# A change to a kernel

A Trainium2 kernel in raw Bass. Each change is traced through the code before it is run; then its result is given, and at the end why.

## The inputs

The reference program's inputs, by name, type and shape:

~~~text
x: float32 [128, 64, 384]
adj: float32 [128, 64, 64]
L0_gnn_W_left: float32 [2, 384, 384]
L0_gnn_W_right: float32 [2, 384, 384]
L0_gnn_W_lin: float32 [2, 384, 384]
L0_gnn_b_lin: float32 [2, 384]
L0_gnn_ln_a: float32 [2, 384]
L0_gnn_ln_b: float32 [2, 384]
L1_gnn_Wl: float32 [2, 384, 384]
L1_gnn_bl: float32 [2, 384]
L1_gnn_Ws: float32 [2, 384, 384]
L1_gnn_bs: float32 [2, 384]
L1_gnn_Wr: float32 [2, 384, 384]
L1_gnn_br: float32 [2, 384]
L1_gnn_ln_w: float32 [2, 384]
L1_gnn_ln_b: float32 [2, 384]
~~~

## The kernel

This version passes the check below. Parts that the changes do not touch are left out, as marked.

~~~python
import numpy as np
import concourse.bass as bass
from concourse import mybir
from contextlib import ExitStack
F32 = mybir.dt.float32
F32R = mybir.dt.float32r
ALU = mybir.AluOpType
ACT = mybir.ActivationFunctionType
AX = mybir.AxisListType
GRAPHS, NODES, D = 128, 64, 384
LAYERS = 2
P = 128
# ... lines 13 to 24 left out
class Plan:
    def __init__(self, body, last, head, skips):
        self.jobs, self.body, self.last = len(body), body, last
        self.ahead = body.index(head[0]) if head else len(body)
        self.behind = len(body) - self.ahead - len(head)
        assert body[self.ahead:self.ahead + len(head)] == head
# ... lines 31 to 34 left out
        for which, steps in (("body", (body, body)), ("last", (body, last))):
# ... lines 36 to 47 left out
        which = "last" if isinstance(step, int) and step == STEPS - 1 else "body"
# ... lines 49 to 86 left out
def network0(nc, core, x, x_t, adj, adj_t, w_left, w_right, w_lin_t, b_lin, ln_a, ln_b, mid, out):
# ... lines 88 to 104 left out
    with ctx:
# ... lines 106 to 123 left out
        half, mhalf = core.half, sb("mhalf", [P, GT])
# ... lines 125 to 127 left out
        scratch, scratch2 = sb("scratch", [P, 8]), sb("scratch2", [P, 4, GT])
# ... lines 129 to 252 left out
        def _(pe):
# ... lines 254 to 256 left out
            pe.wait_ge(bank_full, jobs.ahead)
# ... lines 258 to 434 left out
        def _(pool):
# ... lines 436 to 440 left out
            pool.memset(scratch2[:, :, :], 0.0).then_inc(u_added, 2)
            pool.memset(mhalf[:, :], -0.5).then_inc(made, 1)
# ... lines 443 to 450 left out
            def carry_wait(k):
                pool.tensor_tensor(scratch2[:, k, :], half[:, :], half[:, :], ALU.mult)
# ... lines 453 to 455 left out
            def masks(it, g):
# ... lines 457 to 460 left out
                carry_wait(g)
# ... lines 462 to 471 left out
            def mask_exp(it, l, g):
                n = it * INST + (l * PAIR + g)
                for k in range(2):
                    pool.wait_ge(e_done, n * 2 + (k + 1))
                    pool.tensor_tensor(E[:, 2 * k:2 * k + 2, :], E[:, 2 * k:2 * k + 2, :], AT[g][:, 2 * k:2 * k + 2, :],
                                       ALU.mult).then_inc(p_done, 1)
# ... lines 478 to 489 left out
            def final_deviation(it, g):
                pool.wait_ge(var2_ready, it * PAIR + (g + 1))
                pool.tensor_tensor(RS[g][:, :], VE[:, :], mhalf[:, :], ALU.pow).then_inc(rs_ready, 1)
# ... lines 493 to 531 left out
        def _(dve):
# ... lines 533 to 541 left out
            dve.memset(scratch[:, 0:1], 0.0).then_inc(drained, CREDIT + jobs.ahead)
# ... lines 543 to 546 left out
            dve.memset(scratch[:, 5:6], 0.0).then_inc(bank_full, jobs.ahead)
# ... lines 548 to 575 left out
            def mask_scores(it, l, g, part):
# ... lines 577 to 581 left out
                for k in part:
                    dve.wait_ge(u_full, n * 2 + (k + 1))
                    dve.tensor_tensor(UM[k][:, :, :, :].rearrange("p t s i -> p (t s i)"), ubank[k][:, :],
                                      SM[g][:, 2 * k:2 * k + 2, :, :].rearrange("p t s i -> p (t s i)"),
                                      ALU.mult).then_inc(u_masked, 1)
# ... lines 587 to 590 left out
            def statistics(now, it, l, g):
                if l == 0:
                    dve.wait_ge(stored[g], it * 16 + 16)
                for t0 in range(0, GT, 2):
# ... lines 595 to 600 left out
                    for t in pair:
                        step(dve.tensor_scalar(WS[:, t:t + 1], ps[t][:, D:D + 1], 1e-10, 1e-3, ALU.add, ALU.mult))
# ... lines 603 to 608 left out
                    for t in pair:
# ... lines 610 to 613 left out
                        dve.scalar_tensor_tensor(O[g][:, t, :], ps[t][:, 0:D], MV[:, t, 0:1], gain[l],
                                                 ALU.subtract, ALU.mult).then_inc(drained, 1)
            def factors(now, it, l, g):
                dve.wait_ge(sd_ready, it * INST + (l * PAIR + g + 1))
                own(now, step(dve.scalar_tensor_tensor(FC[:, :], SD[:, :], float(np.sqrt(D / (D - 1.0))), WS[:, :], ALU.mult, ALU.add)))
                own(now, step(dve.reciprocal(FC[:, :], FC[:, :])))
                dve.wait_ge(drained, jobs.drained(("C", l, g, GT - 1), combined(it, l, g)))
            def scale(l, g, tiles):
                s = {}
                for t in tiles:
                    ins = dve.scalar_tensor_tensor(O[g][:, t, :], O[g][:, t, :], FC[:, t:t + 1], beta[l], ALU.mult, ALU.add)
# ... lines 625 to 639 left out
            def final_statistics(now, it, g, s):
# ... lines 641 to 647 left out
                dve.tensor_scalar(scratch[:, 2 + g:3 + g], FC[:, 0:1], 0.0, None, ALU.mult)
# ... lines 649 to 652 left out
            def minus_mean(it, g):
                dve.wait_ge(rs_ready, it * PAIR + (g + 1))
                dve.scalar_tensor_tensor(NB[g][:, :], MV2[:, :, 0], -1.0, RS[g][:, :], ALU.mult, ALU.mult).then_inc(nb_ready, 1)
# ... lines 656 to 726 left out
    def first_mean(dve):
        dve.wait_ge(rs_ready, GROUPS - 1)
        dve.scalar_tensor_tensor(NB[0][:, :], MV2[:, :, 0], -1.0, RS[0][:, :], ALU.mult, ALU.mult).then_inc(nb_ready, 1)
# ... lines 730 to 732 left out
    def last_statistics(dve, pair, done):
# ... lines 734 to 737 left out
        for t in pair:
            dve.tensor_scalar(WS[:, t:t + 1], ps[t][:, D:D + 1], 1e-10, 1e-3, ALU.add, ALU.mult).then_inc(f_done, 1)
# ... lines 740 to 742 left out
        for t in pair:
# ... lines 744 to 747 left out
            dve.scalar_tensor_tensor(O[1][:, t, :], ps[t][:, 0:D], MV[:, t, 0:1], gain[LAST[0]],
                                     ALU.subtract, ALU.mult).then_inc(drained, 1)
    def last_scale(dve, done):
        dve.wait_ge(sd_ready, STEPS * INST)
        dve.wait_ge(f_done, done)
        dve.scalar_tensor_tensor(FC[:, :], SD[:, :], float(np.sqrt(D / (D - 1.0))), WS[:, :], ALU.mult, ALU.add).then_inc(f_done, 1)
# ... lines 754 to 757 left out
        for t in range(GT):
            dve.scalar_tensor_tensor(O[1][:, t, :], O[1][:, t, :], FC[:, t:t + 1], beta[LAST[0]],
                                     ALU.mult, ALU.add).then_inc(f_done, 1)
# ... lines 761 to 764 left out
def network1(nc, core, carried_over, x, b_upper, b_self, b_lower, ln_w, ln_b, out):
# ... lines 766 to 783 left out
    with ctx:
# ... lines 785 to 808 left out
        mhalf = sb("mhalf", [P, GT])
# ... lines 810 to 813 left out
        scratch, scratch2 = sb("scratch", [P, 12]), sb("scratch2", [P, 4, GT])
# ... lines 815 to 821 left out
        em_done, es_done, dg_done, p_hi, p_lo = (
            sem(n) for n in ("em_done", "es_done", "dg_done", "p_hi", "p_lo"))
# ... lines 824 to 892 left out
        def _(pe):
            pe.wait_ge(bank_full, jobs.ahead)
# ... lines 895 to 946 left out
            def body(it, first=False, last=False):
                for k in range(INST):
                    l, g = divmod(k, PAIR)
                    ahead = (it + (k == INST - 1), *following(k))
# ... lines 951 to 959 left out
                    if following(k)[0]:
                        head(*ahead)
                    project(it, l, g, 3, (LOWER, SELF))
                    if on:
                        score_parts(*ahead)
                    combine(it, l, g, range(0, 1))
                    if on:
                        scores(*ahead)
# ... lines 968 to 979 left out
        def _(act):
# ... lines 981 to 1003 left out
                for t in range(GT):
                    for q in range(2):
                        own = slice(q * NODES, (q + 1) * NODES)
                        ins = act.activation(E[own, t, :], high[own, t, own], ACT.Exp, scale=TEMPER, bias=NT[own, t:t + 1],
                                             accum_out=Z[g][own, t:t + 1])
                ins.then_inc(z_done, 1)
            def deviations(it, l, g):
                act.wait_ge(nm_ready, it * INST + (l * PAIR + g + 1))
                for t in range(GT):
                    ins = act.activation(HS[:, t, :], O[g][:, t, :], ACT.Square, bias=NM[:, t:t + 1], scale=1.0,
                                         accum_out=VS[:, t:t + 1])
                ins.then_inc(dev_done, 1)
            def last_deviations(it, l, g):
                act.wait_ge(nm_ready, it * INST + (l * PAIR + g + 1))
                for t in range(GT):
                    act.activation(HS[:, t, :], O[g][:, t, :], ACT.Square, bias=NM[:, t:t + 1], scale=1.0,
                                   accum_out=VS[:, t:t + 1]).then_inc(sq_done, 1)
            def normalise_half(i, tiles):
                act.wait_ge(nb_half, i + 1)
                for t in tiles:
                    act.activation(O[1][:, t, :], O[1][:, t, :], ACT.Identity, bias=NB[1][:, t:t + 1],
                                   scale=RS[1][:, t:t + 1]).then_inc(o_half[i], 1)
            def split_r(it, l, g, t, which=(UPPER, LOWER)):
                for m in which:
                    act.wait_ge(drained, jobs.drained(("R", l, g, (t, m)), it))
                    act.activation(HL[0][:, m, t, 0:D], HB[:, (2 * t + m) % SLOTS, :], ACT.Copy).then_inc(hl_hi, 1)
            def split_p(it, l, g):
                pl, pg = divmod((l * PAIR + g - 1) % INST, PAIR)
                act.wait_ge(em_done, it * INST + (l * PAIR + g + 2))
                act.wait_ge(bank_full, jobs.done(("C", pl, pg, GT - 1), it - (l == 0 and g == 0)))
                act.activation(PR[0][:, :, :, :], EM[:, :, :, :], ACT.Copy).then_inc(p_hi, 1)
            def normalise(it, g):
                act.wait_ge(nb_ready, it * PAIR + (g + 2))
                for t in range(GT):
                    ins = act.activation(O[g][:, t, :], O[g][:, t, :], ACT.Identity, bias=NB[g][:, t:t + 1], scale=RS[g][:, t:t + 1])
                ins.then_inc(o_out, 1)
            def body(it, first=False, last=False):
                for k in range(INST):
                    l, g = divmod(k, PAIR)
                    ahead = (it + (k == INST - 1), *following(k))
                    on = not (last and k == INST - 1)
                    split_r(it, l, g, 0)
                    split_r(it, l, g, 1)
                    if k == 0 and first:
                        split_x(0, 1, first=True)
                    split_p(it, l, g)
                    split_r(it, l, g, 2)
                    split_r(it, l, g, 3, (UPPER,))
                    if following(k)[0]:
                        split_t(*ahead)
                    split_r(it, l, g, 3, (LOWER,))
                    if on:
                        copy_hlo(*ahead)
                    if k >= PAIR and not last:
                        split_x(it + 1, k - PAIR)
                    if on:
                        exps(*ahead)
                    if on:
                        deviations(it, l, g)
                    else:
                        last_deviations(it, l, g)
                    if k == 0:
                        normalise(it - 1, 1)
                    if k == INST - 1:
                        normalise(it, 0)
            split_x(0, 0, first=True)
            first_normalise(act)
            copy_hlo(0, 0, 0)
            exps(0, 0, 0)
            body(0, first=True)
            with act.Fori(1, STEPS - 1, 1) as it:
                body(it)
            body(STEPS - 1, last=True)
            normalise_half(0, HALVES[0])
            normalise_half(1, HALVES[1][0:1])
        @block.gpsimd
        def _(pool):
            pool.memset(scratch2[:, 0, :], 0.0).then_inc(p_lo, 1)
            pool.memset(scratch2[:, 1, :], 0.0).then_inc(es_done, 1)
            pool.memset(mhalf[:, :], -0.5).then_inc(made, 1)
# ... lines 1084 to 1091 stand in the diff
                pool.wait_ge(a_in[g], (it + 1) * 16)
                for m in (UPPER, LOWER, SELF):
                    ins = pool.tensor_tensor(AM[g][:, m], A[g][:, :, 0:NODES], SIDES[:, m], ALU.mult)
                ins.then_inc(a_free[g], 1)
            def make_sides():
                whole = MS[:, :, :, :].rearrange("p s t j -> p (s t j)").rearrange("p (m j) -> p m j", j=P)
                pool.memset(whole[:, 3, :], 1.0).then_inc(made, 1)
                pool.wait_ge(made, 2)
                for m, (op, sign) in ((UPPER, (ALU.is_gt, -1)), (LOWER, (ALU.is_gt, 1)), (SELF, (ALU.is_equal, 1))):
                    pool.affine_select(out=whole[:, m:m + 1, :], in_=whole[:, 3:4, :], compare_op=op, fill=0.0, base=0,
                                       pattern=[[0, 1], [-sign, P]], channel_multiplier=sign).then_inc(made, 1)
                pool.wait_ge(made, 5)
                for q in range(2):
                    own = slice(q * NODES, (q + 1) * NODES)
                    for t in range(GT):
                        pool.tensor_tensor(SIDES[own, :, t, :], whole[own, 0:3, own], whole[own, 0:3, own], ALU.mult).then_inc(made, 1)
                pool.wait_ge(made, 5 + 2 * GT)
            def split_x(it, g):
                for c in range(KC):
                    pool.wait_ge(ht_hi, (it * INST + g) * KC + (c + 1))
                    pool.tensor_tensor(HT[g][:, 1, c, :], XT[g][:, c, :], as_f32(HT[g][:, 0, c, :]), ALU.subtract).then_inc(xt_lo, 1)
            def split_r(it, l, g, t):
                n = it * INST + (l * PAIR + g)
                for m in (UPPER, LOWER):
# ... lines 1116 to 1127 stand in the diff
                pool.wait_ge(dg_done, n + 1)
                pool.tensor_tensor(ES[:, :, :], E[:, :, :], AM[g][:, 2], ALU.mult).then_inc(es_done, 1)
            def split_p(it, l, g):
                pool.wait_ge(p_hi, it * INST + (l * PAIR + g + 1))
                pool.tensor_tensor(PR[1][:, :, :, :].rearrange("p s t i -> p (s t i)"), EM[:, :, :, :].rearrange("p s t i -> p (s t i)"),
                                   as_f32(PR[0][:, :, :, :]).rearrange("p s t i -> p (s t i)"), ALU.subtract).then_inc(p_lo, 1)
            def deviation(it, l, g):
                pool.wait_ge(var_ready, it * INST + (l * PAIR + g + 1))
                pool.tensor_tensor(FC[:, :], VV[:, :], mhalf[:, :], ALU.pow).then_inc(sd_ready, 1)
            def final_deviation(it, g):
                pool.wait_ge(var2_ready, it * PAIR + (g + 2))
                pool.tensor_tensor(RS[g][:, :], VE[:, :], mhalf[:, :], ALU.pow).then_inc(rs_ready, 1)
            def body(it, first=False, last=False):
                for k in range(INST):
                    l, g = divmod(k, PAIR)
                    ahead = (it + (k == INST - 1), *following(k))
                    on = not (last and k == INST - 1)
                    split_r(it, l, g, 0)
                    split_r(it, l, g, 1)
                    if k == 0 and first:
                        split_x(0, 1)
                    split_p(it, l, g)
                    split_r(it, l, g, 2)
                    split_r(it, l, g, 3)
                    if k >= PAIR and not last:
                        split_x(it + 1, k - PAIR)
                    if k == 0:
                        final_deviation(it - 1, 1)
                    if k == INST - 1:
                        final_deviation(it, 0)
# ... lines 1158 to 1169 stand in the diff
            body(STEPS - 1, last=True)
            for i, tiles in enumerate(HALVES):
                own = slice(tiles.start, tiles.stop)
                pool.wait_ge(ve_half, i + 1)
                pool.tensor_tensor(RS[1][:, own], VE[:, own], mhalf[:, own], ALU.pow).then_inc(rs_half, 1)
        V_RESIDUAL = 4 * GT - 1
        V_STEPS = INST * (GT + 2) + PAIR * V_RESIDUAL
        @block.vector
        def _(dve):
            dve.memset(scratch[:, 2:3], 0.0).then_inc(stored[0], 16)
            dve.memset(scratch[:, 4:5], 0.0).then_inc(dg_done, 1)
            dve.memset(scratch[:, 8:9], 0.0).then_inc(v_done, GT + 1)
            dve.memset(scratch[:, 9:10], 0.0).then_inc(bank_full, jobs.ahead)
            dve.memset(as_f32(HLO[0:NODES, :, NODES:P]), CROSS)
            dve.memset(as_f32(HLO[NODES:P, :, 0:NODES]), CROSS).then_inc(cross_made, 1)
            count = [GT + 1]
            def step(ins):
                count[0] += 1
                ins.then_inc(v_done, 1)
                return count[0]
            def own(it, k):
                dve.wait_ge(v_done, it * V_STEPS + k)
            def full(name, it):
                dve.wait_ge(bank_full, jobs.done(name, it))
                return bank[jobs.bank_of[name]]
            def turn_x(it, g, first=False):
                m = it * PAIR + g
                dve.wait_ge(xb_in, m * (XB_DMAS * 16))
                if not first:
                    dve.wait_ge(xt_lo, (m - 1) * KC)
                for c in range(KC):
                    dve.transpose(XT[g][:, c, :], XB[:, c, :]).then_inc(xt_made, 1)
            def split_t(it, l, g):
                for c in range(KC):
                    ps = full(("T", l, g, c), it)
                    dve.wait_ge(ht_hi, (it * INST + (l * PAIR + g)) * KC + (c + 1))
                    hi, lo = as_f32(HT[g][:, 0, c, :]), HT[g][:, 1, c, :]
                    dve.scalar_tensor_tensor(lo, ps[:, :], 0.0, hi, ALU.max, ALU.subtract).then_inc(drained, 1)
            def maxima(it, l, g):
                n = it * INST + (l * PAIR + g)
                dve.wait_ge(u_full, n + 1)
                dve.tensor_reduce(MX[:, :], high, AX.X, ALU.max).then_inc(mx_done, 1)
                dve.wait_ge(mx_done, n + 1)
                dve.tensor_scalar(NT[:, :], MX[:, :], -TEMPER, None, ALU.mult).then_inc(bias_ready, 1)
            def add_bias(it, l, g, t, which=(UPPER, LOWER, SELF)):
                n = it * INST + (l * PAIR + g)
                for m in which:
                    ps = full(("R", l, g, (t, m)), it)
                    if m == SELF:
                        dst = HS[:, t, :]
                    else:
                        dve.wait_ge(hl_lo, n * (2 * GT) + (2 * t + m + 1))
                        dst = HB[:, (2 * t + m) % SLOTS, :]
                    dve.tensor_tensor(dst, ps[:, 0:D], bias[:, l, m], ALU.add).then_inc(drained, 1)
            def turn_masked(it, l, g):
                n = it * INST + (l * PAIR + g)
                dve.wait_ge(p_lo, n + 1)
                dve.wait_ge(ms_done, n + 1)
                turned = EM[:, :, :, :].rearrange("p s t i -> p (s t) i")
                rows = MS[:, :, :, :].rearrange("p s t j -> p (s t) j")
                for q in range(2):
                    first, second = (slice(q * NODES + a * HALF, q * NODES + (a + 1) * HALF) for a in range(2))
                    dve.transpose(turned[first, :, first], rows[first, :, 0:HALF])
                    dve.transpose(turned[second, :, second], rows[second, :, HALF:NODES])
                    dve.transpose(turned[second, 0:GT, first], rows[first, 0:GT, HALF:NODES])
                    ins = dve.transpose(turned[first, GT:2 * GT, second], rows[second, GT:2 * GT, 0:HALF])
                ins.then_inc(em_done, 1)
            def diagonal(it, l, g):
                dve.wait_ge(es_done, it * INST + (l * PAIR + g + 2))
                dve.tensor_reduce(DG[:, :], ES[:, :, :], AX.X, ALU.add).then_inc(dg_done, 1)
            def sums(it, l, g, between=lambda t: None):
                n = it * INST + (l * PAIR + g)
                dve.wait_ge(dg_done, n + 2)
                dve.wait_ge(drained, jobs.drained(("R", l, g, (GT - 1, SELF)), it))
                if l == 0:
                    dve.wait_ge(stored[g], it * 16 + 16)
                for t in range(GT):
                    ps = full(("C", l, g, t), it)
                    step(dve.tensor_scalar(SS[:, t:t + 1], ps[:, D:D + 1], DG[:, t:t + 1], None, ALU.add))
                    dve.scalar_tensor_tensor(O[g][:, t, :], HS[:, t, :], DG[:, t:t + 1], ps[:, 0:D],
                                             ALU.mult, ALU.add, accum_out=SM[:, t:t + 1]).then_inc(drained, 1)
                    between(t)
                dve.wait_ge(drained, jobs.drained(("C", l, g, GT - 1), it))
                dve.tensor_scalar(NM[:, :], SM[:, :], -1.0 / D, None, ALU.mult).then_inc(nm_ready, 1)
                dve.wait_ge(z_done, n + 1)
                dve.scalar_tensor_tensor(DEN[:, :], Z[g][:, :], 1e-10, SS[:, :], ALU.mult, ALU.add).then_inc(den_done, 1)
                dve.wait_ge(den_done, n + 1)
                step(dve.scalar_tensor_tensor(D2[:, :], DEN[:, :], 1e-12, DEN[:, :], ALU.mult, ALU.mult))
# ... lines 1258 to 1260 left out
            def add_variance(now):
                own(now, count[0])
                dve.scalar_tensor_tensor(VV[:, :], VS[:, :], 1.0 / D, D2[:, :], ALU.mult, ALU.add).then_inc(var_ready, 1)
            def centre(l, g, tiles):
                for t in tiles:
                    ins = dve.scalar_tensor_tensor(O[g][:, t, :], O[g][:, t, :], NM[:, t:t + 1], gain[:, l, :],
                                                   ALU.add, ALU.mult)
                if GT - 1 in tiles:
                    step(ins)
            def scale(now, it, l, g, tiles):
# ... lines 1271 to 1274 left out
                for t in tiles:
                    ins = dve.scalar_tensor_tensor(O[g][:, t, :], O[g][:, t, :], FC[:, t:t + 1], beta[:, l, :], ALU.mult, ALU.add)
# ... lines 1277 to 1294 left out
                if t == GT - 1:
                    dve.wait_ge(x_free[g], it + 1 + g)
                else:
                    own(now, s[t])
                s[t] = step(dve.bn_stats(ST2[:, t, :], O[g][:, t, :]))
            def final_statistics(now, it, g, s, tiles=range(GT)):
                for t in tiles:
                    tile_statistics(now, it, g, s, t)
                own(now, s[GT - 1])
                dve.tensor_scalar(scratch[:, 10 + g:11 + g], gain[:, 0, 0:1], 0.0, None, ALU.mult)
                for t in range(GT):
                    s[t] = step(dve.bn_aggr(MV2[:, t, :], ST2[:, t, :]))
                own(now, s[GT - 1])
                dve.tensor_scalar(VE[:, :], MV2[:, :, 1], 1e-5, None, ALU.add).then_inc(var2_ready, 1)
            def minus_mean(it, g):
                dve.wait_ge(rs_ready, it * PAIR + (g + 2))
                dve.scalar_tensor_tensor(NB[g][:, :], MV2[:, :, 0], -1.0, RS[g][:, :], ALU.mult, ALU.mult).then_inc(nb_ready, 1)
            def body(it, first=False, last=False):
                if not first:
                    count[0] = 0
                for k in range(INST):
                    l, g = divmod(k, PAIR)
                    ahead = (it + (k == INST - 1), *following(k))
                    on = not (last and k == INST - 1)
                    before, pl, pg = it if k else it - 1, *divmod((k - 1) % INST, PAIR)
                    ended = {}
                    some = k or not first
                    add_bias(it, l, g, 0, (UPPER, LOWER))
                    if some:
                        variance(it, before, pl, pg)
                        centre(pl, pg, range(0, 2))
                    add_bias(it, l, g, 0, (SELF,))
                    if some:
                        centre(pl, pg, range(2, GT))
                    else:
                        turn_x(0, 1, first=True)
                    add_bias(it, l, g, 1, (UPPER,))
                    if some:
                        ended.update(scale(it, before, pl, pg, range(0, 2)))
                    add_bias(it, l, g, 1, (LOWER,))
                    if some:
                        ended.update(scale(it, before, pl, pg, range(2, GT)))
                    add_bias(it, l, g, 1, (SELF,))
                    turn_masked(it, l, g)
                    if not some:
                        ended.update(carried)
                    elif ended:
                        residual(it, before, pg, range(GT - 1), ended)
                    add_bias(it, l, g, 2)
                    diagonal(it, l, g)
                    add_bias(it, l, g, 3, (UPPER,))
                    if following(k)[0]:
                        split_t(*ahead)
                    add_bias(it, l, g, 3, (LOWER, SELF))
                    if 0 < k < INST - 1 and not last:
                        turn_x(it + 1, k - 1)
                    if not some:
                        dve.wait_ge(c_in, 16 * (5 * LAYERS - 3))
                        dve.wait_ge(core.stored[0], core.all_stored)
                    if ended:
                        if some:
                            residual(it, before, pg, range(GT - 1, GT), ended)
                        if on:
                            final_statistics(it, before, 1 - g, ended)
                    if on:
                        maxima(*ahead)
                        if ended:
                            minus_mean(before, 1 - g)
                        sums(it, l, g)
                    else:
                        sums(it, l, g, between=lambda t: tile_statistics(it, before, pg, ended, t) if t < 2 else None)
                        final_statistics(it, before, pg, ended, range(2, GT))
                assert count[0] == V_STEPS, (count[0], V_STEPS)
            first_mean(dve)
            last_statistics(dve, (0, 1), 0)
            for c in range(KC):
                dve.wait_ge(ht_hi, c + 1)
                dve.tensor_tensor(HT[0][:, 1, c, :], spare[c][:, :], as_f32(HT[0][:, 0, c, :]), ALU.subtract).then_inc(xt_lo, 1)
            last_statistics(dve, (2, 3), 6)
            dve.memset(scratch[:, 0:1], 0.0).then_inc(drained, CREDIT + jobs.ahead)
            maxima(0, 0, 0)
            last_scale(dve, 11)
            dve.memset(EM[:, :, :, :], 0.0).then_inc(em_done, 1)
            carried = {}
            residual(0, -1, 1, range(GT), carried)
            dve.wait_ge(b_in, 16 * 3)
            body(0, first=True)
            with dve.Fori(1, STEPS - 1, 1) as it:
                body(it)
            body(STEPS - 1, last=True)
            last = LAYERS - 1, 1
            for t in range(GT):
                if t == GT - 1:
                    dve.wait_ge(sq_done, GT)
                    add_variance(STEPS - 1)
                    count[0] = 0
                else:
                    dve.wait_ge(sq_done, t + 1)
                centre(*last, range(t, t + 1))
            minus_mean(STEPS - 1, 0)
            def half_chain(i, tiles, s):
                s.update(scale(STEPS, STEPS - 1, *last, tiles))
                residual(STEPS, STEPS - 1, 1, tiles, s)
                for t in tiles:
                    tile_statistics(STEPS, STEPS - 1, 1, s, t)
                own(STEPS, s[tiles[-1]])
                for t in tiles:
                    s[t] = step(dve.bn_aggr(MV2[:, t, :], ST2[:, t, :]))
                own(STEPS, s[tiles[-1]])
                dve.tensor_scalar(VE[:, tiles.start:tiles.stop], MV2[:, tiles.start:tiles.stop, 1], 1e-5, None, ALU.add).then_inc(ve_half, 1)
            def half_mean(i, tiles):
                own = slice(tiles.start, tiles.stop)
                dve.wait_ge(rs_half, i + 1)
                dve.scalar_tensor_tensor(NB[1][:, own], MV2[:, own, 0], -1.0, RS[1][:, own], ALU.mult, ALU.mult).then_inc(nb_half, 1)
            s = {}
            half_chain(0, HALVES[0], s)
            half_mean(0, HALVES[0])
            half_chain(1, HALVES[1], s)
            half_mean(1, HALVES[1])
            dve.wait_ge(nb_half, 2)
            for t in HALVES[1][1:]:
                dve.tensor_scalar(O[1][:, t, :], O[1][:, t, :], RS[1][:, t:t + 1], NB[1][:, t:t + 1],
                                  ALU.mult, ALU.add).then_inc(o_half[1], 1)
NAMES = ["x", "adj", "L0_gnn_W_left", "L0_gnn_W_right", "L0_gnn_W_lin", "L0_gnn_b_lin", "L0_gnn_ln_a", "L0_gnn_ln_b",
         "L1_gnn_Wl", "L1_gnn_bl", "L1_gnn_Ws", "L1_gnn_bs", "L1_gnn_Wr", "L1_gnn_br", "L1_gnn_ln_w", "L1_gnn_ln_b"]
QUARTERED = ["L0_gnn_W_lin", "L0_gnn_b_lin", "L0_gnn_ln_a", "L0_gnn_ln_b"]
TURNED = ["L0_gnn_W_lin", "L1_gnn_Wl", "L1_gnn_Ws", "L1_gnn_Wr"]
def program(nc, a, mid, x1, out):
    with ExitStack() as ctx:
        core = Core(nc, ctx, (a["L1_gnn_Wl"], a["L1_gnn_Wr"], a["L1_gnn_Ws"]), a["adj"])
        carried_over = network0(nc, core, a["x"], a["x_t"], a["adj"], a["adj_t"], a["L0_gnn_W_left"], a["L0_gnn_W_right"], a["L0_gnn_W_lin"],
                 a["L0_gnn_b_lin"], a["L0_gnn_ln_a"], a["L0_gnn_ln_b"], mid, x1)
        network1(nc, core, carried_over, x1, a["L1_gnn_bl"], a["L1_gnn_bs"], a["L1_gnn_br"],
                 a["L1_gnn_ln_w"], a["L1_gnn_ln_b"], out)
def kernel(**inputs):
    import concourse.bacc as bacc
    from concourse.bass_utils import run_bass_kernel_spmd as run
    nc = bacc.Bacc("TRN2", target_bir_lowering=False, num_devices=1)
    arrays, aps = {}, {}
    rows = np.asarray(inputs["x"]).reshape(GROUPS, GT * P, KC, P)
    laid = {"x": np.asarray(inputs["x"]).reshape(GRAPHS * NODES, D),
            "x_t": rows.transpose(0, 3, 2, 1),
            "adj_t": np.asarray(inputs["adj"]).transpose(0, 2, 1)}
    for name in TURNED:
        laid[name] = np.asarray(inputs[name]).transpose(0, 2, 1)
    for name in QUARTERED:
        v = np.asarray(laid[name] if name in laid else inputs[name]).copy()
        v[0] = v[0].reshape(v.shape[1:-1] + (KC, P // 32, 32)).swapaxes(-3, -2).reshape(v.shape[1:])
        laid[name] = v
    for name in NAMES + ["x_t", "adj_t"]:
        v = np.ascontiguousarray(laid[name] if name in laid else inputs[name])
        arrays["in_" + name] = v
        aps[name] = nc.dram_tensor("in_" + name, v.shape, F32, kind="ExternalInput").ap()
    x1 = nc.dram_tensor("x1", (GRAPHS * NODES, D), F32, kind="Internal").ap()
    out = nc.dram_tensor("out", (GRAPHS * NODES, D), F32, kind="ExternalOutput").ap()
    mid = nc.dram_tensor("mid", (PAIR * GT * P, D), F32, kind="Internal").ap()
    program(nc, aps, mid, x1, out)
    r = run(nc, [arrays], core_ids=[0])
    return r.results[0]["out"].reshape(GRAPHS, NODES, D)
~~~

## The check

Each version is built for the chip and then run in the instruction-level simulator with its race detector on. The run must end, and the outputs must be finite and agree with the reference within bounds. A version can fail by a data race, a semaphore race, a deadlock, NaN or inf, wrong values, a read of memory that it has not written, or a refusal by the build. The simulator fills memory that was never written with NaN and refuses most reads of bytes that still belong to an earlier tile.

## Change 1, to the kernel above

~~~diff
--- before.py
+++ after.py
@@ -1084,8 +1084,6 @@
             pool.wait_ge(made, 1)
             pool.memset(as_f32(HL[1][:, :, :, D:HLW]), 0.0)
             pool.memset(as_f32(HL[0][:, :, :, D:HLW]), 1.0).then_inc(hl_lo, SLOTS)
-            def carry_wait(k):
-                pool.tensor_tensor(scratch2[:, k, :], mhalf[:, :], mhalf[:, :], ALU.mult)
             def masks(it, g):
                 if not (isinstance(it, int) and it == 0 and g == 0):
                     pool.wait_ge(es_done, it * INST + (PAIR + g + 2 - INST))
@@ -1116,12 +1114,13 @@
                     pool.wait_ge(hl_hi, n * (2 * GT) + (2 * t + m + 1))
                     pool.tensor_tensor(HL[1][:, m, t, 0:D], HB[:, (2 * t + m) % SLOTS, :], as_f32(HL[0][:, m, t, 0:D]),
                                        ALU.subtract).then_inc(hl_lo, 1)
-            def diagonal(it, l, g):
+            def masked(it, l, g, first=False):
                 n = it * INST + (l * PAIR + g)
                 if l == 0:
                     pool.wait_ge(a_free[g], it + 1)
                 pool.wait_ge(z_done, n + 1)
-                pool.wait_ge(em_done, n + 1)
+                if not first:
+                    pool.wait_ge(em_done, n + 1)
                 for side in (UPPER, LOWER):
                     ins = pool.tensor_tensor(MS[:, side], E[:, :, :], AM[g][:, side], ALU.mult)
                 ins.then_inc(ms_done, 1)
@@ -1158,12 +1157,12 @@
                     if on and following(k)[0] == 0:
                         masks(it + (k == INST - 1), following(k)[1])
                     if on:
-                        diagonal(*ahead)
+                        masked(*ahead)
                     deviation(it, l, g)
             make_sides()
             masks(0, 0)
             last_power(pool)
-            diagonal(0, 0, 0)
+            masked(0, 0, 0, first=True)
             body(0, first=True)
             with pool.Fori(1, STEPS - 1, 1) as it:
                 body(it)
~~~

### Trace

1. The hunks, in order.
   - Network1's Pool block loses the definition of `carry_wait`, which names `scratch2` and `mhalf`.
   - `diagonal` on Pool becomes `masked(it, l, g, first=False)`. With `first` set, `pool.wait_ge(em_done, n + 1)` is skipped before the writes of `MS`.
   - The call in Pool's `body` becomes `masked(*ahead)`, so the wait stays.
   - The opening call becomes `masked(0, 0, 0, first=True)`, which drops `em_done >= 1`.

2. Names. Does anything still call network1's `carry_wait`? The printed `masks`, `make_sides`, `split_r`, `masked` and `body` do not. Network0 has its own `carry_wait`, defined in its own Pool block. DVE's `diagonal` is a separate function in the vector block, and `diagonal(it, l, g)` there still resolves to it. The removed body was never issued from a printed line, so no instruction or increment goes with it. A call from `last_power` or a left-out line cannot be seen.

3. What `em_done` counts. `dve.memset(EM[:, :, :, :], 0.0).then_inc(em_done, 1)` gives 1. Each `turn_masked` adds one, so `turn_masked(n)` leaves n + 2. Pool's wait for n + 1 therefore means that `turn_masked(n - 1)` has finished reading `MS`. For n = 0 there is no such reader.

4. Is `MS` free for the first `masked`? `make_sides` used it through `whole`: memset, three `affine_select`, then eight reads into `SIDES`. The count of `made` is 1 for `mhalf`, 2 after the memset, 5 after the selects, and 5 + 2·4 = 13 after the products. The closing `pool.wait_ge(made, 5 + 2 * GT)` waits for 13, so every read of `whole` has completed, across the Q7 cores too. Pool was already writing these bytes before the removed wait, so that wait did not hand over the buffer.

5. Are the other inputs of `masked(0, 0, 0)` ready? `AM[0]` is written by `masks(0, 0)`, whose last product raises `a_free[0]`; `pool.wait_ge(a_free[g], it + 1)` waits for 1. `E` is written by `exps(0, 0, 0)`, and `z_done >= 1` covers it. The `ES` write still follows `dg_done >= 1`, the DVE credit. Nothing in this function touches `EM`.

6. Trips. n = 1, the call from instance 0 of `body(0)`, waits for `em_done >= 2`: the memset plus `turn_masked(0)`. DVE's `turn_masked(0)` waits for `ms_done >= 1`, which `masked(0, 0, 0)` now raises earlier. A middle n still waits for n + 1. The last instance issues no `masked` because `on` is false. No increment is removed and one wait is, so no cycle is added.

7. The removed wait also gave a transitive order: memset of `EM`, then Pool, then `ms_done`, then the transposes into `EM`. Can `turn_masked(0)` now write `EM` over an unfinished memset? Both are DVE instructions. `turn_masked` itself waits only for `p_lo >= 1`, a Pool credit, and `ms_done >= 1`, whose chain goes through `maxima(0, 0, 0)`, issued before the memset. So those two no longer prove it.

8. What lies between on DVE: `residual`, `turn_x`, and six `add_bias` writes. For (1, LOWER), idx = 3, the wait is `hl_lo >= 4`. The starting credit is `SLOTS`. With `SLOTS` at 3 or less, the wait needs Pool's `split_r`, which follows Act's `split_r` after `drained` from an `add_bias` issued behind the memset. With 4 or more it passes on credit. The value of `SLOTS` and the waits in `residual` are left out.

9. DVE order itself. The Trainium skill describes a strict FIFO queue for this engine and says a next op normally does not start until the pipe empties, but warns that this is no fence for a read after a write and that an op not held may start earlier. Here it is a write over a write, with many DVE instructions between, several of them behind cross-engine waits. The skill does not list this pair as a failing case. Its warning leaves a residual doubt about a detector that wants a semaphore here.

10. Act's first read of `EM` in `split_p` waits for `em_done >= 2`. Both increments come from the DVE queue, memset first, so the count cannot reach 2 without the transposes. The values are also right: zeros first, transposed blocks over them. `em_done` has one incrementing engine throughout.

11. Weighing: `MS`, `E` and `AM` are proven ready, and the semaphore counts stand. The riskiest access is the first `MS` write, closed by `pool.wait_ge(made, 5 + 2 * GT)`. The one open point is the `EM` memset against the first transposes; if it fails, it would be reported as a data race. The forecast is a pass.

Verdict before the run: it passes the check (chance of passing: 70 in 100).

### Result

The version failed with a data race.

~~~text
RaceCondition: Single-core race (core 0)
WRITE(core_late) without proper synchronization with prior op WRITE(core_late) which is DVE instruction #1449, but this WRITE is only synchronized with DVE instructions through #1448.
Prior Instruction I-9207 : DVE Memset wait:S[core_n0_f_done]>=17 out=[dt.float32@core_late_set:[[1024, 128], [1, 1024]]] mode=Const constant=0  update:S[n1_em_done]++1
Current Instruction I-9235 : DVE StreamTranspose wait:S[n1_ms_done]>=1 out=[dt.float32@core_late_set:[[1024, 32], [128, 8], [1, 32]]] in=[dt.float32@n1_ms_set:[[512, 32], [64, 8], [1, 32]]] 
~~~

## Trying a fix

Steps 7 and 9 name this fault: the `EM` memset is DVE instruction #1449 (I-9207), and transpose I-9235, behind `ms_done >= 1`, is synchronized only through #1448. DVE needs its own wait for `em_done >= 1`; one before `body(0, first=True)` suffices, since later instances keep Pool's wait.

~~~diff
--- before.py
+++ after.py
@@ -1377,4 +1377,5 @@
             carried = {}
             residual(0, -1, 1, range(GT), carried)
+            dve.wait_ge(em_done, 1)
             dve.wait_ge(b_in, 16 * 3)
             body(0, first=True)
~~~

The wait orders the completed memset before every transpose of `turn_masked(0)`. Its increment stands earlier in the same DVE queue, so no cycle arises, and the next increment of `em_done` is issued after the wait. `masked(0, 0, 0, first=True)` stays free of the wait. The remaining risk is another early Pool access, such as the `ES` write, whose bytes in left-out lines relied on the removed order; that seems small. Chance of passing: 91 in 100.

The patched version passed the check.

The run confirms that one DVE wait for the completed memset closes the race; the patched version was not run on a chip. The patch cures the fault and keeps the whole change. It gives up only letting DVE go on into `body(0, first=True)` with the memset's completion unobserved. A wait for `em_done >= n + 1` inside `turn_masked` is another place, with a wait in every instance.

## Why change 1 failed

The checker's message gives the rule: queue order on DVE does not count as completion of an earlier write to the same bytes. Before the change, the printed protection was a round trip: Pool waited for the memset's increment before it wrote `MS` and raised `ms_done`, on which the first transposes wait.

Whether a chip would be harmed is unclear. The Trainium skill measures stale same-engine reads after writes and says one intervening DVE op removes them. Here the pair is two writes, with many DVE instructions between.

The trace in hindsight. Step 7 reached the pair: the two waits of `turn_masked` "no longer prove it". Step 9 then reduced it to a "residual doubt", resting on the strict FIFO queue and "many DVE instructions between". Step 10 called the values right, zeros first, which assumed the order that step 9 had left in doubt. Step 11 forecast a pass with the point open, and it named the first `MS` write the riskiest access, while the one that failed was the first transpose into `EM`. The printed code showed the habit to follow: `step` and `own` put a semaphore wait between dependent DVE operations, and `maxima` has `dve.wait_ge(mx_done, n + 1)` right after its own reduce. A dropped wait that carried the memset's only printed completion therefore needed a replacement.

Step 8 left the `hl_lo` wait and the waits in `residual` as possible cover. A wait that followed the increment of a later DVE instruction would have been cover. The message shows that no such wait stood before this transpose, so the branch with `SLOTS` at 3 or less did not apply. Step 3 counted rightly, but its remark that n = 0 has no earlier reader of `MS` considers only one of the wait's two duties.

To carry over. When a first-trip wait on another engine is removed, check what its semaphore's initial increment proved complete, and whether a DVE write and a later DVE read or write of the same bytes were ordered only through that round trip. If so, an in-order queue does not satisfy this checker.
